# A change to a kernel

A Trainium2 kernel in raw Bass. Each change is traced through the code before it is run; then its result is given, and at the end why.

## The inputs

From the reference program:

~~~python
kernel_name = 'mk_gnn_resnorm_d4_gnn_r16_126f6d'
~~~

The reference program's inputs, by name, type and shape:

~~~text
x: float32 [6250, 128]
src: int32 [100000]
dst: int32 [100000]
L0_gnn_Wq: float32 [128, 128]
L0_gnn_Wk: float32 [128, 128]
L0_gnn_Wv: float32 [128, 128]
L0_gnn_Wo: float32 [128, 128]
L0_gnn_bo: float32 [128]
L0_gnn_W1: float32 [256, 128]
L0_gnn_b1: float32 [256]
L0_gnn_W2: float32 [128, 256]
L0_gnn_b2: float32 [128]
L0_gnn_bn1_w: float32 [128]
L0_gnn_bn1_b: float32 [128]
L0_gnn_bn2_w: float32 [128]
L0_gnn_bn2_b: float32 [128]
L1_gnn_Wq: float32 [128, 128]
L1_gnn_bq: float32 [128]
L1_gnn_Wk: float32 [128, 128]
L1_gnn_bk: float32 [128]
L1_gnn_Wv: float32 [128, 128]
L1_gnn_bv: float32 [128]
L1_gnn_Wskip: float32 [128, 128]
L1_gnn_bskip: float32 [128]
L1_gnn_Wbeta: float32 [384, 1]
L2_gnn_W1: float32 [128, 100]
L2_gnn_b1: float32 [100]
L2_gnn_W2: float32 [100, 100]
L2_gnn_b2: float32 [100]
L2_gnn_W3: float32 [100, 100]
L2_gnn_b3: float32 [100]
L2_gnn_W4: float32 [100, 128]
L2_gnn_b4: float32 [128]
L3_gnn_W1a: float32 [128, 256]
L3_gnn_b1a: float32 [256]
L3_gnn_W1b: float32 [256, 256]
L3_gnn_b1b: float32 [256]
L3_gnn_W2a: float32 [256, 256]
L3_gnn_b2a: float32 [256]
L3_gnn_W2b: float32 [256, 128]
L3_gnn_b2b: float32 [128]
~~~

## The kernel

This version passes the check below. Parts that the changes do not touch are left out, as marked.

~~~python
from contextlib import ExitStack
import concourse.bass as bass
from concourse import mybir
P = 128
NODES, EDGES, D = 6250, 100000, 128
BLOCKS = -(-NODES // P)
LAST = NODES - (BLOCKS - 1) * P
TILES = -(-EDGES // P)
GB = 7
GROUPS = BLOCKS // GB
GN = GB * P
HALF = 4
RINGS = 8
UNROLL = 2 * HALF
TURNS = -(-(TILES + BLOCKS - 1) // UNROLL)
STEPS = TURNS * UNROLL
# ... lines 17 to 22 left out
H1, C1 = 4, D // 4
HID = 100
A0 = D + H0 + 1
A1 = D + H1
# ... lines 27 to 41 left out
AX = mybir.AxisListType
ds = bass.ds
# ... lines 44 to 73 left out
class Memory:
    def __init__(self, nc, ctx):
# ... lines 76 to 87 left out
        self.small = sb("small", 512)
        self.eps = sb("eps", 1)
        self.mean_var, self.scale, self.shift = self.small[:, 360:362], self.small[:, 362:363], self.small[:, 363:364]
        self.norm = sb("norm", BLOCKS)
# ... lines 92 to 98 left out
        self.ps = ctx.enter_context(nc.psum_tensor("ps", [P, 8 * 512], F32))
        self.big = sb("big", BLOCKS * A0 + BLOCKS * D)[:, :]
    def shared(self, nc, ctx, tag=""):
# ... lines 102 to 109 left out
        arena = sb("arena", ARENA)
        self.used = 0
        def take(n, dt=F32):
# ... lines 113 to 116 left out
            assert self.used <= ARENA, self.used
            return part if dt == F32 else part.bitcast(dt)
        big = self.big
        self.sums = big
# ... lines 121 to 128 left out
        self.feat = take(BLOCKS * P)
        rows = take(UNROLL * 2 * D)
        after_rows = self.used
        self.rows = split(rows, UNROLL, 2 * D)
        self.hit = split(take(UNROLL * P), 2, HALF, P)
        self.hitT = split(take(UNROLL * P), 2, HALF, P)
        self.prod = take(HALF * D)
# ... lines 136 to 139 left out
        self.stage_a, self.stage_b = pair[:, 0:GN], pair[:, GN:2 * GN]
        self.stage_c = take(2 * GN)
        self.stage_d = rows[:, 0:2 * GN]
        self.local = take(COLS)
        self.src = take(COLS, I32)
        self.idx = take(UNROLL, I32)
        self.block = take(COLS, I32)
        self.pick0 = take(COLS)
        self.pick1 = take(COLS)
        self.dst_rows = take(COLS)
        ring = take(4 * HALF * 2 * D)
# ... lines 151 to 157 stand in the diff
        self.local16 = hits[:, half:half + COLS // 2].bitcast(F16)
        self.ident16 = hits[:, half + COLS // 2:half + COLS // 2 + P // 2].bitcast(BF16)
        self.used = 0
        self.rows_i = take(2 * COLS, I32)
        self.rows_f = take(2 * COLS)
        over = [big[:, k * WCOLS:(k + 1) * WCOLS] for k in range(4)] + [ring[:, 0:WCOLS], ring[:, WCOLS:2 * WCOLS], hits[:, 0:WCOLS]]
        assert 4 * WCOLS <= BLOCKS * A0
        self.wramp, self.wtile, self.window = over[0:3]
        self.wwork = over[3:6]
        self.wint = over[6].bitcast(I32)
        self.wints = [take(WCOLS, I32)]
        assert self.used <= BLOCKS * P
        self.used = after_rows
        self.wints += [take(WCOLS, I32) for _ in range(2)]
        assert self.used <= before_pair
# ... lines 173 to 178 left out
        self.spread, at = {}, 0
        spreads = SPREAD if again else SPREAD[:2]
        self.spreads = spread = sb("spread", sum(n for _, n in spreads))
        for name, n in spreads:
            self.spread[name] = spread[:, at:at + n]
# ... lines 184 to 187 left out
class Counting:
# ... lines 189 to 199 left out
        counted = sb("counted", 2 * HALF * WIDE, U8)
        self.counted = split(counted, 2, HALF, WIDE)
# ... lines 202 to 207 left out
    def load_to(self, engine, regs, c):
        engine.load(regs[:HALF], self.tables[0:1, ds(c * HALF, HALF)])
    def load_of(self, engine, regs, c):
        engine.load(regs[HALF:], self.tables[32:33, ds(c * HALF, HALF)])
# ... lines 212 to 221 left out
def count_place(dve, ct, c, r, first=0, last=WIDE):
# ... lines 223 to 261 left out
        self.block, self.flag = block, flag
# ... lines 263 to 288 left out
            def _(sp):
                for s in sems:
                    sp.sem_clear(s)
        self.block = self.ctx.enter_context(nc.Block())
# ... lines 293 to 297 left out
def copies(ap, axis, n):
    ap = ap.unsqueeze(axis)
    shape = list(ap.shape)
    shape[axis] = n
    return ap.broadcast_to(shape)
def group_rows(table, g):
    return table[ds(g * GN, GN), :].rearrange("(b p) f -> p b f", p=P)
# ... lines 305 to 307 left out
def wait(engine, sem, n):
    if not (isinstance(n, int) and n <= 0):
        engine.wait_ge(sem, n)
def registers(nc, engine, name, n=HALF):
# ... lines 312 to 346 left out
        def _(pool):
            pool.iota(ints[:, 0:COLS], [[1, COLS]], base=0, channel_multiplier=0).then_inc(made, 1)
            pool.iota(ints[:, COLS:COLS + ROWS], [[P, ROWS]], base=0, channel_multiplier=1).then_inc(made, 1)
            pool.memset(m.ones[:, :], 1.0).then_inc(made, 1)
# ... lines 351 to 438 left out
def hits(dve, m, h, first):
# ... lines 440 to 444 left out
        before = m.gathered_before
        m.gathered_before += 16 * TURNS
        @block.gpsimd
        def _(pool):
            gathers(pool, m, table, f, idx_copied, issued, free, gathered)
# ... lines 450 to 478 left out
def attend(nc, m, ct, adj, table):
    with Phase(nc, "at0", "used added hit_ready turned copied q_ready multiplied "
# ... lines 481 to 483 left out
        before = m.gathered4_before
        m.gathered4_before += 64 * (2 * TURNS // RINGS)
        raw = m.raw[:, :].rearrange("p (a n) -> p a n", a=2)
        summed = lambda k: m.ps[:, 256 * k:256 * k + A0]
        @block.sync
        def _(sp):
            regs = registers(nc, sp, "at0sp", 2 * HALF)
            for c in range(4):
                count_store(sp, ct, regs, adj, c, c)
            with sp.Fori(1, AT_GROUPS // 4) as i:
                for r in range(4):
                    count_store(sp, ct, regs, adj, 4 * i + r, r)
            for r in range(4):
                sp.wait_ge(ct.stored[r], 32 * (AT_GROUPS // 4))
        @block.gpsimd
        def _(pool):
            gathers4(pool, m, table, weighted, gathered, before)
# ... lines 501 to 571 left out
        def _(dve):
# ... lines 573 to 580 left out
            def half(i, j, h, r, c, first=False):
                rows = m.ring4[r].rearrange("p (k n) -> p k n", k=HALF)
                prod = m.prod[:, :].rearrange("p (k n) -> p k n", k=HALF)
# ... lines 584 to 650 left out
def score(nc, m, ct, adj, table, edge_values):
    with Phase(nc, "sc1", "free hit_ready turned copied q_ready multiplied reduced "
               + " ".join(f"kept{r}" for r in range(RINGS)), m.gathered4) as (
            block, free, hit_ready, turned, copied, q_ready, multiplied, reduced, *kept_gathered):
        before = m.gathered4_before
# ... lines 656 to 669 left out
        def _(pool):
            gathers4(pool, m, table, free, gathered, before)
# ... lines 672 to 741 left out
        def _(dve):
            prod = m.prod[:, :].rearrange("p (k n) -> p k n", k=HALF)
# ... lines 744 to 793 left out
def places_of_blocks(dve, m, ct, vec):
# ... lines 795 to 814 left out
    steps = lambda t: t[:, 0:STEPS].rearrange("p (j k) -> p j k", k=HALF)
# ... lines 816 to 827 left out
def sum_values(nc, m, ct, edge_values):
    with Phase(nc, "va1", "used made hot hit_ready weights_ready weighted evacuated closed read0 read1 read2 read3") as (
# ... lines 830 to 834 left out
        hit = [m.hit[:, 0], m.hit[:, 1], m.hitT[:, 0], m.hitT[:, 1]]
# ... lines 836 to 839 left out
        def _(sp):
            def load(j, r):
                wait(sp, weighted, j - 3)
                sp.dma_start(m.ring4[r].rearrange("p (k n) -> p k n", k=HALF)[:, :, 0:D],
                             edge_values[ds(j * P, P), :].rearrange("p (k f) -> p k f", k=HALF)).then_inc(read[r], 16)
# ... lines 845 to 861 left out
        def _(pe):
            regs = registers(nc, pe, "va1pe", 4 * PLACE)
            def load(j):
                pe.load(regs, ct.tables[0:1, ds(j * PLACE, 4 * PLACE)])
# ... lines 866 to 899 left out
        def _(act):
            regs = registers(nc, act, "va1act", 4 * PLACE)
            def load(j):
                act.load(regs, ct.tables[0:1, ds(j * PLACE, 4 * PLACE)])
            def convert(j, r):
                act.wait_ge(hot, j + 1)
                wait(act, used, j - 3)
                act.activation(hit[r], hit16[:, r].rearrange("p n k -> p k n"), ACT.Copy).then_inc(hit_ready, 1)
            def evacuate(j, r):
# ... lines 909 to 911 left out
                act.activation(m.sums[:, ds(to, TRIO_SUMS)], m.ps[:, ds(of, TRIO_SUMS)], ACT.Copy).then_inc(evacuated, 1)
# ... lines 913 to 927 left out
        def _(dve):
            def weigh(j, r):
                wait(dve, used, j - 3)
                dve.tensor_tensor(
                    msg[r][:, :, 0:D].rearrange("p k (n c) -> p k n c", c=C1),
                    m.ring4[r].rearrange("p (k n) -> p k n", k=HALF)[:, :, 0:D].rearrange("p k (n c) -> p k n c", c=C1),
                    copies(m.weight[:, ds(j * (HALF * H1), HALF * H1)].rearrange("p (k n) -> p k n", n=H1), 3, C1),
                    ALU.mult).then_inc(weighted, 1)
            def one_hots(j, r):
                wait(dve, hit_ready, j - 3)
                dve.tensor_tensor(hit16[:, r], ct.fours[:, 0:P, :], copies(local16[:, ds(j * HALF, HALF)], 1, P),
# ... lines 939 to 952 left out
def softmax_rows(nc, m, ct):
    with Phase(nc, "sr1", "turned copied placed taken vec") as (block, turned, copied, placed, taken, vec):
        by_step = m.score.rearrange("p (s h) -> p h s", h=H1)
        turned_scores = m.stage_c[:, 0:H1 * P]
        turned_picks = m.stage_a[:, 0:2 * P]
        @block.tensor
        def _(pe):
            for j in range(ROWS):
                c = slice(j * P, (j + 1) * P)
# ... lines 962 to 970 left out
                pe.matmul(m.bank(2 + j % 2), turned_picks[:, 0:P], turned_scores, start=True,
                          stop=(j == ROWS - 1)).then_inc(placed, 1)
                if j:
                    pe.matmul(m.bank(2 + (j - 1) % 2), turned_picks[:, P:2 * P], turned_scores,
                              start=False, stop=True).then_inc(placed, 1)
        @block.scalar
        def _(act):
            for j in range(ROWS):
                act.wait_ge(turned, j + 1)
                if j:
                    act.wait_ge(placed, 2 * j - 1)
                act.activation(turned_scores, m.bank(0), ACT.Copy).then_inc(copied, 1)
                act.activation(turned_picks, m.bank(1, 2 * P), ACT.Copy).then_inc(copied, 1)
        @block.vector
        def _(dve):
            places_of_blocks(dve, m, ct, vec)
            for j in range(ROWS):
# ... lines 988 to 995 stand in the diff
        carried = m.small[:, 128:128 + ROWS * 2 * H1].rearrange("p (j q h) -> p j q h", q=2, h=H1)
        row = lambda t, a=0: t[0:H1, a:a + COLS]
        last_max, first_max = row(m.stage_a), row(m.stage_b)
        first_dst, last_dst = row(m.stage_c), row(m.stage_c, COLS)
        flat = m.hit.rearrange("p a k n -> p (a k n)")
        flat_t = m.hitT.rearrange("p a k n -> p (a k n)")
# ... lines 1002 to 1007 stand in the diff
                    for to, q in ((m.fwd, 0), (m.bwd, 1)):
                        start = -BIG if starts is None else starts[:, j, q, h:h + 1]
                        if q == 0:
                            dve.tensor_tensor_scan(to[:, j, h, :], links[:, j, 0:P], m.srow[:, j, h, :], start,
                                                   ALU.add, ALU.max).then_inc(sem, 1)
                        else:
                            dve.tensor_tensor_scan(to[:, j, h, ::-1], links[:, j, P:0:-1], m.srow[:, j, h, ::-1], start,
                                                   ALU.add, ALU.max).then_inc(sem, 1)
        @block.vector
        def _(dve):
            dve.memset(links[:, :, 0:1], 0.0).then_inc(linked, 1)
            dve.memset(links[:, :, P:P + 1], 0.0).then_inc(linked, 1)
            dve.tensor_tensor(links[:, :, 1:P], dst[:, :, 1:P], dst[:, :, 0:P - 1], ALU.is_equal).then_inc(linked, 1)
            dve.wait_ge(linked, 3)
            dve.tensor_scalar(links[:, :, 1:P], links[:, :, 1:P], -1.0, BIG, ALU.add, ALU.mult).then_inc(linked, 1)
            dve.wait_ge(linked, 4)
            run(dve, None, first)
            dve.wait_ge(first, 2 * ROWS * H1)
            dve.tensor_copy(ends_of[:, :, 0, :], m.fwd[:, :, :, P - 1]).then_inc(ends, 1)
# ... lines 1027 to 1032 stand in the diff
            dve.wait_ge(rowed, 4)
            dve.memset(cont[:, 0:1], 0.0).then_inc(seven, 1)
            dve.tensor_tensor(cont[:, 1:COLS], first_dst[:, 1:COLS], last_dst[:, 0:COLS - 1], ALU.is_equal).then_inc(seven, 1)
            dve.tensor_tensor(single, first_dst, last_dst, ALU.is_equal).then_inc(seven, 1)
            dve.memset(backward[:, COLS - 1:COLS], 0.0).then_inc(seven, 1)
            dve.wait_ge(seven, 4)
            dve.tensor_tensor(onward, cont, single, ALU.mult).then_inc(seven, 1)
            dve.tensor_tensor(backward[:, 0:COLS - 1], cont[:, 1:COLS], single[:, 0:COLS - 1], ALU.mult).then_inc(seven, 1)
            dve.wait_ge(seven, 6)
            for t_, f_ in ((onward, onward), (backward, backward), (penalty, cont)):
                dve.tensor_scalar(t_, f_, -1.0, BIG, ALU.add, ALU.mult).then_inc(seven, 1)
            dve.wait_ge(seven, 9)
            dve.tensor_tensor_scan(onward, onward, last_max, -BIG, ALU.add, ALU.max).then_inc(chained, 1)
            dve.tensor_tensor_scan(backward[:, ::-1], backward[:, ::-1], first_max[:, ::-1], -BIG, ALU.add, ALU.max).then_inc(chained, 1)
            dve.wait_ge(chained, 2)
            dve.memset(last_max[:, 0:1], -BIG).then_inc(chained, 1)
# ... lines 1049 to 1054 stand in the diff
            run(dve, carried, second)
            dve.wait_ge(second, 2 * ROWS * H1)
            for j in range(ROWS):
                dve.tensor_tensor(m.fwd[:, j], m.fwd[:, j], m.bwd[:, j], ALU.max).then_inc(maxed, 1)
# ... lines 1059 to 1069 stand in the diff
                act.wait_ge(maxed, ROWS + j + 1)
                act.activation(m.srow[:, j], m.srow[:, j], ACT.Exp, scale=float(C1) ** -0.5).then_inc(exped, 1)
        @block.tensor
        def _(pe):
            pe.wait_ge(ends, 4)
            for q in range(4):
                for j in range(ROWS):
                    mm = pe.transpose(m.ps[0:H1, 1024 * q + j * P:1024 * q + (j + 1) * P], ends_of[:, j, q, :], m.ident[:, :])
                mm.then_inc(turned, 1)
            pe.wait_ge(chained, 6)
            pe.wait_ge(rowed, 4)
# ... lines 1081 to 1083 left out
            mm.then_inc(back, 1)
            for j in range(ROWS):
                pe.wait_ge(exped, j + 1)
# ... lines 1087 to 1093 left out
                mm.then_inc(drawn, 1)
CHUNKS = ((0, 512), (512, GN))
def blocks(ap, n=P):
    return ap.rearrange("p (b n) -> p b n", n=n)
def turn_blocks(pe, m, bank, of, rows=P):
    for b in range(GB):
        out = m.ps[0:rows, 512 * bank + b * P:512 * bank + (b + 1) * P]
        mm = pe.transpose(out, of[:, b * P:b * P + rows], m.ident[:, :])
    return mm
# ... lines 1103 to 1107 left out
def normalize(dve, m, at, to, stats, summing, root, rooted, inverted, step, g):
    six = m.small[:, 256:256 + 6 * GB].rearrange("p (b n) -> p b n", n=6)
    two = m.small[:, 304:304 + 2 * GB].rearrange("p (b n) -> p b n", n=2)
    std = m.small[:, 320:320 + GB]
    base = g * (2 * GB)
    for b in range(GB):
        dve.bn_stats(six[:, b, :], at[:, b * P:(b + 1) * P]).then_inc(stats, 1)
    dve.wait_ge(stats, base + GB)
    dve.sem_inc(summing, 1)
    for b in range(GB):
        dve.bn_aggr(two[:, b, :], six[:, b, :]).then_inc(stats, 1)
    dve.wait_ge(rooted, g + 1)
    dve.reciprocal(std, root).then_inc(inverted, 1)
    dve.wait_ge(inverted, g + 1)
    for b in range(GB):
        dve.tensor_scalar(to[:, b * P:(b + 1) * P], at[:, b * P:(b + 1) * P], two[:, b, 0:1], std[:, b:b + 1],
                          ALU.subtract, ALU.mult).then_inc(step, 1)
def take_roots(act, m, root, stats, rooted, g):
    two = m.small[:, 304:304 + 2 * GB].rearrange("p (b n) -> p b n", n=2)
    act.wait_ge(stats, g * (2 * GB) + 2 * GB)
    act.activation(root, two[:, :, 1], ACT.Sqrt, bias=m.eps[:, 0:1]).then_inc(rooted, 1)
def batch_stats(dve, m, stats, weight, bias, rooted, scaled):
    n, parts = 250, NODES // 250
    six = m.small[:, 0:6 * parts].rearrange("p (b n) -> p b n", n=6)
    for b in range(parts):
        dve.bn_stats(six[:, b, :], m.feat[:, b * n:(b + 1) * n]).then_inc(stats, 1)
    dve.wait_ge(stats, parts)
    dve.bn_aggr(m.mean_var, m.small[:, 0:6 * parts]).then_inc(stats, 1)
    dve.wait_ge(rooted, 1)
    dve.reciprocal(m.scale, m.scale).then_inc(scaled, 1)
    dve.wait_ge(scaled, 1)
    dve.tensor_tensor(m.scale, m.scale, weight, ALU.mult).then_inc(scaled, 1)
    dve.wait_ge(scaled, 2)
    dve.tensor_tensor(m.shift, m.mean_var[:, 0:1], m.scale, ALU.mult).then_inc(scaled, 1)
    dve.wait_ge(scaled, 3)
    dve.tensor_tensor(m.shift, bias, m.shift, ALU.subtract).then_inc(scaled, 1)
def batch_root(act, m, stats, rooted):
    act.wait_ge(stats, NODES // 250 + 1)
    act.activation(m.scale, m.mean_var[:, 1:2], ACT.Sqrt, bias=m.eps[:, 0:1]).then_inc(rooted, 1)
# ... lines 1147 to 1152 left out
        def _(sp):
            with sp.Fori(0, GROUPS) as g:
                sp.wait_ge(done, g + 1)
                sp.dma_start(m.stage_c[:, 0:GN], t["xT"][:, ds(g * GN, GN)]).then_inc(loaded, 16)
# ... lines 1157 to 1178 left out
        def _(pe):
            with pe.Fori(0, GROUPS) as g:
                pe.wait_ge(scaled_in, g + 1)
                turn_blocks(pe, m, 0, m.stage_a).then_inc(turned, 1)
                pe.wait_ge(copied, g + 1)
                feature_product(pe, m, 2, [(m.w["wo"][:, 0, :], m.stage_b)]).then_inc(out, 1)
        @block.scalar
        def _(act):
            with act.Fori(0, GROUPS) as g:
                act.wait_ge(turned, g + 1)
                act.activation(m.stage_b[:, :], m.ps[:, 0:GN], ACT.Copy).then_inc(copied, 1)
            act.wait_ge(degs, 1)
            act.activation(m.norm[:, :], deg, ACT.Sqrt).then_inc(rooted2, 1)
            batch_root(act, m, stats, rooted)
def feed_forward(nc, m):
    with Phase(nc, "ff0", "normed hidden relu0 relu1 out done stats rooted scaled") as (
# ... lines 1195 to 1197 left out
        def _(act):
            act.sem_inc(done, 1)
            with act.Fori(0, GROUPS) as g:
                act.wait_ge(done, g + 1)
                act.activation(m.stage_a[:, :], m.feat[:, ds(g * GN, GN)], ACT.Identity,
                               bias=m.shift, scale=m.scale).then_inc(normed, 1)
                act.wait_ge(hidden, g * 2 + 1)
                act.activation(act0, m.ps[:, 0:GN], ACT.Relu, bias=m.column["b1"][:, 0:1]).then_inc(relu0, 1)
            batch_root(act, m, stats, rooted)
        @block.tensor
        def _(pe):
            with pe.Fori(0, GROUPS) as g:
                pe.wait_ge(normed, g + 1)
                for o in range(2):
                    feature_product(pe, m, 2 * o, [(m.w["w1"][:, 0, o * P:(o + 1) * P], m.stage_a)]).then_inc(hidden, 1)
                pe.wait_ge(relu0, g + 1)
                pe.wait_ge(relu1, g + 1)
                feature_product(pe, m, 4, [(m.w["w2"][:, 0, :], act0), (m.w["w2"][:, 1, :], act1)]).then_inc(out, 1)
        @block.vector
        def _(dve):
            with dve.Fori(0, GROUPS) as g:
                dve.wait_ge(hidden, g * 2 + 2)
                dve.tensor_scalar(act1, m.ps[:, 1024:1024 + GN], m.column["b1"][:, 1:2], 0.0, ALU.add, ALU.max).then_inc(relu1, 1)
                dve.wait_ge(out, g + 1)
                dve.scalar_tensor_tensor(m.feat[:, ds(g * GN, GN)], m.ps[:, 2048:2048 + GN], m.column["b2"],
                                         m.stage_a[:, :], ALU.add, ALU.add).then_inc(done, 1)
            dve.wait_ge(done, GROUPS + 1)
            batch_stats(dve, m, stats, m.column["n2w"], m.column["n2b"], rooted, scaled)
def project1(nc, m, t, table, x_table):
    with Phase(nc, "pr1", "normed turned added stats summing rooted inverted lned turned2 copied2 projected "
# ... lines 1228 to 1230 left out
        before = m.stored_before
        m.stored_before += 16 * GROUPS
        root = m.small[:, 330:330 + GB]
        x = m.ring4[0][:, 0:GN]
        @block.sync
        def _(sp):
            for g in range(GROUPS):
                wait(sp, added, g)
                sp.dma_start(blocks(x), group_rows(t["x"], g)).then_inc(x_in, 16)
                sp.wait_ge(lned, g * GB + GB)
                sp.dma_start(group_rows(x_table, g), blocks(m.stage_b[:, :])).then_inc(kept, 16)
            sp.wait_ge(kept, 16 * (GROUPS + 1))
        @block.scalar
        def _(act):
            act.sem_inc(done, 1)
            with act.Fori(0, GROUPS) as g:
                act.wait_ge(done, g + 1)
                act.activation(m.stage_d[:, 0:GN], m.feat[:, ds(g * GN, GN)], ACT.Identity,
                               bias=m.shift, scale=m.scale).then_inc(normed, 1)
                take_roots(act, m, root, stats, rooted, g)
                act.wait_ge(turned2, g + 1)
                act.activation(m.stage_a[:, :], m.ps[:, 1024:1024 + GN], ACT.Copy).then_inc(copied2, 1)
# ... lines 1253 to 1255 left out
        def _(pe):
            pe.sem_inc(evened, 4)
            with pe.Fori(0, GROUPS) as g:
                pe.wait_ge(normed, g + 1)
                turn_blocks(pe, m, 0, m.stage_d).then_inc(turned, 1)
                pe.wait_ge(lned, g * GB + GB)
                turn_blocks(pe, m, 2, m.stage_b).then_inc(turned2, 1)
                pe.wait_ge(copied2, g + 1)
                for b in range(GB):
                    if b >= 4:
                        pe.wait_ge(evac, g * 3 * GB + 3 * (b - 3))
                    pe.matmul(m.bank(4 + b % 4), m.stage_a[:, b * P:(b + 1) * P], m.w["wqkvs"][:, 0, :],
                              start=True, stop=True).then_inc(projected, 1)
        @block.vector
        def _(dve):
            dve.sem_inc(kept, 16)
            with dve.Fori(0, GROUPS) as g:
                dve.wait_ge(turned, g + 1)
                dve.wait_ge(x_in, g * 16 + 16)
                dve.wait_ge(kept, g * 16 + 16)
                dve.tensor_tensor(m.stage_b[:, :], m.ps[:, 0:GN], x, ALU.add).then_inc(added, 1)
                dve.wait_ge(added, g + 1)
                normalize(dve, m, m.stage_b, m.stage_b, stats, summing, root, rooted, inverted, lned, g)
                bias = m.spread["bqkvs"]
                dve.wait_ge(stage_free, g + 1)
                for b in range(GB):
                    dve.wait_ge(projected, g * GB + b + 1)
                    ps = m.bank(4 + b % 4)
                    at = (g * GB + b) * D
                    dve.tensor_tensor(m.q[:, ds(at, D)], ps[:, 0:D], bias[:, 0:D], ALU.add).then_inc(evac, 1)
                    dve.tensor_tensor(m.stage_c[:, b * 2 * D:(b + 1) * 2 * D], ps[:, D:3 * D], bias[:, D:3 * D],
                                      ALU.add).then_inc(evac, 1)
                    dve.tensor_tensor(m.feat[:, ds(at, D)], ps[:, 3 * D:4 * D], bias[:, 3 * D:4 * D], ALU.add).then_inc(evac, 1)
        @block.gpsimd
        def _(pool):
            kv = blocks(m.stage_c[:, :], 2 * D)
            pool.sem_inc(stage_free, 1)
            with pool.Fori(0, GROUPS) as g:
                pool.wait_ge(evac, g * 3 * GB + 3 * GB)
                pool.dma_start(group_rows(table, g), kv).then_inc(stored, 16)
# ... lines 1296 to 1392 stand in the diff
        loaded, stored = (loaded0, loaded1), (stored0, stored1)
        xT, kv = (m.stage_a, m.stage_b), (m.stage_c, m.stage_d)
        dst_i, src_i = m.rows_i[:, 0:COLS], m.rows_i[:, COLS:2 * COLS]
        dst_f, src_f = m.rows_f[:, 0:COLS], m.rows_f[:, COLS:2 * COLS]
        q = WCOLS // 4
        two = m.wwork[0:2]
        a, b, c = m.wwork
        rank, first_i, first_f = m.small[:, 0:ROWS], m.small[:, 8:8 + ROWS].bitcast(I32), m.small[:, 16:16 + ROWS]
        ps4 = lambda k: m.ps[:, 2048 * k:2048 * (k + 1)].rearrange("p (n q) -> p n q", n=4)[:, :, 0:q]
        by4 = lambda x: x.rearrange("p (n q) -> p n q", n=4)
        @block.sync
        def _(sp):
            for to, name in ((dst_i, "dst"), (src_i, "src")):
                sp.dma_start(to.rearrange("p (j e) -> p j e", e=P),
                             t[name].rearrange("(j p) e -> p j e", p=P)).then_inc(rows_in, 16)
            def load(g):
                wait(sp, projected, (g - 1) * GB)
                sp.dma_start(xT[g % 2], t["xT"][:, g * GN:(g + 1) * GN]).then_inc(loaded[g % 2], 16)
            load(0)
            load(1)
            sp.wait_ge(rows_in, 32)
            for g in range(GROUPS):
                if g + 2 < GROUPS:
                    load(g + 2)
                sp.wait_ge(copied, (g + 1) * GB)
                sp.dma_start(group_rows(table, g), blocks(kv[g % 2], 2 * D)).then_inc(stored[g % 2], 16)
# ... lines 1419 to 1421 left out
        def _(act):
            for g in range(GROUPS):
                wait(act, stored[g % 2], 16 * (g // 2))
                for b in range(GB):
                    act.wait_ge(projected, g * GB + b + 1)
                    act.activation(m.q[:, (g * GB + b) * D:(g * GB + b + 1) * D], m.bank(b)[:, 0:D], ACT.Copy)
                    act.activation(kv[g % 2][:, b * 2 * D:(b + 1) * 2 * D], m.bank(b)[:, D:3 * D], ACT.Copy).then_inc(copied, 1)
        @block.gpsimd
        def _(pool):
            pool.iota(m.wint, [[1, WCOLS]], base=0, channel_multiplier=0).then_inc(made, 1)
            pool.memset(ct.slots[:, :], 0.0).then_inc(made, 1)
        @block.vector
        def _(dve):
            n = 0
            def then(op):
                nonlocal n
                n += 1
                op.then_inc(vec, 1)
                dve.wait_ge(vec, n)
# ... lines 1441 to 1447 left out
            then(dve.tensor_copy(ct.fours, copies(m.wramp[:, 0:WIDE], 2, HALF)))
            for j in range(ROWS):
                if j >= 2:
                    dve.wait_ge(counted, 4 * (j - 1))
                dve.tensor_scalar(two[j % 2], m.wramp, rank[:, j:j + 1], None, ALU.is_ge).then_inc(compared, 1)
            dve.wait_ge(counted, 4 * ROWS)
            then(dve.tensor_scalar(by4(m.wtile), ps4(0), -1.0, 0.0, ALU.add, ALU.max))
            for j in range(ROWS):
                if j >= 2:
                    dve.wait_ge(drawn, j - 1)
                dve.tensor_scalar(two[j % 2], m.wtile, m.tile_id[:, j:j + 1], None, ALU.is_equal).then_inc(picked, 1)
            then(dve.tensor_tensor(m.window, m.wramp, m.wtile, ALU.subtract))
            dve.wait_ge(drawn, ROWS)
# ... lines 1461 to 1473 left out
            first, second, third, fourth = (ct.tables[32 * k:32 * (k + 1), :] for k in range(4))
# ... lines 1475 to 1512 left out
        def _(pe):
# ... lines 1514 to 1518 left out
            for j in range(ROWS):
                pe.wait_ge(picked, j + 1)
                for k in range(8):
                    rows = (dst_f, src_f)[k // 4]
# ... lines 1523 to 1577 left out
        self.rest = m.big[:, 0:BLOCKS * P]
# ... lines 1579 to 1581 left out
        self.x_in = [sb(f"x_in{k}", CHUNK) for k in range(2)]
# ... lines 1583 to 1591 left out
        self.six = sb("dense_six", 6 * TRIO)[:, :].rearrange("p (b n) -> p b n", n=6)
        self.two = sb("dense_two", 2 * TRIO)[:, :].rearrange("p (b n) -> p b n", n=2)
        self.root, self.inverse = sb("dense_root", TRIO), sb("dense_inverse", TRIO)
        self.peak = sb("dense_peak", 2)
def dense(nc, m, d, t, tables, adj, out):
# ... lines 1597 to 1599 left out
    with Phase(nc, "de", names) as (
# ... lines 1601 to 1604 left out
        counts_in, norm_in, x_in = (counts_in0, counts_in1), (norm_in0, norm_in1), (x_in0, x_in1)
# ... lines 1606 to 1613 left out
        def group(k):
            return k * GROUP, min(GROUP, BLOCKS - k * GROUP)
# ... lines 1616 to 1635 left out
        def _(sp):
            def load(g):
                u, kind, b, n, e = item(g)
                wait(sp, by_act, (g - 1) * SHARE["a"])
                wait(sp, by_dve, (g - 1) * SHARE["d"])
                wait(sp, by_pool, (g - 1) * SHARE["p"])
                sp.dma_start(d.counts[g % 2][:, 0:n * SLOTS * WIDE].rearrange("p (b w) -> p b w", b=n),
                             adj[b * P:(b + n) * P, :].rearrange("(b p) w -> p b w", p=P)).then_inc(counts_in[g % 2], 16)
# ... lines 1644 to 1700 left out
        def _(pool):
            for g in range(total):
                for k, who in enumerate(SHARES):
                    if who == "p":
                        to, of = moving_pair(g, k)
                        wait(pool, eaten, g * len(SHARES) + k - MOVING + 1)
                        pool.wait_ge(whole, g + 1)
                        pool.tensor_copy(to, of).then_inc(by_pool, 1)
# ... lines 1709 to 1776 left out
        def _(act):
# ... lines 1778 to 1781 left out
            def step(g, k):
# ... lines 1783 to 1791 left out
                if kind in ("gin", "gin_right") and k == 5:
                    act.wait_ge(hidden, upto("hidden", e))
                    act.activation(d.b[:, 0:width], m.bank(2, width), ACT.Relu,
                                   bias=m.column["b1a" if kind == "gin" else "b2a"][:, 0:1]).then_inc(relu0, 1)
                if kind == "gin" and k == 12:
                    act.wait_ge(rowed, upto("rowed", e))
                    two = d.h[:, 0:2 * width].rearrange("p (b o f) -> p b o f", o=2, f=P)
# ... lines 1799 to 1827 left out
        def _(dve):
# ... lines 1829 to 1925 left out
            rows = d.rest[:, :].rearrange("p (b f) -> p b f", f=P)
# ... lines 1927 to 1971 left out
    def _(sp):
        with sp.Fori(0, GROUPS) as g:
            sp.wait_ge(placed, g + 1)
            if xed is not None:
                sp.wait_ge(xed, g + 1)
            sp.sem_inc(done, 1)
            sp.dma_start(group_rows(table, g), blocks(m.sums[:, ds(g * GN, GN)])[:, :, 0:f]).then_inc(stored, 16)
        sp.wait_ge(stored, 16 * GROUPS)
def gcn_step(nc, m, tag, weight, bias, f, table):
    with Phase(nc, tag, "scaled turned relued projected placed stored done") as (
            block, scaled, turned, relued, projected, placed, stored, done):
        @block.vector
        def _(dve):
            dve.sem_inc(done, 1)
            with dve.Fori(0, GROUPS) as g:
                s = blocks(m.sums[:, ds(g * GN, GN)])
                norm = m.norm[:, ds(g * GB, GB)]
# ... lines 1989 to 1995 left out
        def _(pe):
            with pe.Fori(0, GROUPS) as g:
                pe.wait_ge(scaled, g + 1)
                turn_blocks(pe, m, 0, m.stage_a, HID).then_inc(turned, 1)
                pe.wait_ge(relued, g + 1)
                for b in range(GB):
                    mm = pe.matmul(m.ps[:, 1024 + b * P:1024 + b * P + f], m.stage_b[0:HID, b * P:(b + 1) * P],
                                   weight[0:HID, 0, :], start=True, stop=True)
                mm.then_inc(projected, 1)
        @block.scalar
        def _(act):
            with act.Fori(0, GROUPS) as g:
                act.wait_ge(turned, g + 1)
                act.activation(m.stage_b[0:HID, :], m.ps[0:HID, 0:GN], ACT.Relu, bias=bias[0:HID, :]).then_inc(relued, 1)
        store_sums(block, m, table, f, placed, None, stored, done)
def gcn_end(nc, m, table):
    with Phase(nc, "ge2", "vec stats summing rooted inverted lned xed placed stored done") as (
            block, vec, stats, summing, rooted, inverted, lned, xed, placed, stored, done):
        root = m.small[:, 330:330 + GB]
        steps = 3
        @block.vector
        def _(dve):
            dve.sem_inc(done, 1)
            with dve.Fori(0, GROUPS) as g:
                a, b = m.stage_a[:, :], m.stage_b[:, :]
                after = lambda n: dve.wait_ge(vec, g * steps + n)
# ... lines 2022 to 2033 left out
        def _(act):
            with act.Fori(0, GROUPS) as g:
                take_roots(act, m, root, stats, rooted, g)
                act.wait_ge(lned, g * GB + GB)
                act.activation(m.x[:, ds(g * GN, GN)], m.stage_b[:, :], ACT.Copy).then_inc(xed, 1)
        @block.sync
        def _(sp):
            with sp.Fori(0, GROUPS) as g:
                sp.wait_ge(placed, g + 1)
                sp.wait_ge(xed, g + 1)
                sp.sem_inc(done, 1)
                sp.dma_start(group_rows(table, g), blocks(m.gin_sums[:, ds(g * GN, GN)])).then_inc(stored, 16)
            sp.wait_ge(stored, 16 * GROUPS)
# ... lines 2047 to 2051 left out
        def _(act):
            act.sem_inc(done, 1)
            with act.Fori(0, GROUPS) as g:
                act.wait_ge(done, g + 1)
                act.activation(m.stage_a[:, :], m.gin_sums[:, ds(g * GN, GN)], ACT.Copy).then_inc(staged, 1)
                act.wait_ge(turned, g + 1)
                act.activation(m.stage_b[:, :], m.ps[:, 0:GN], ACT.Copy).then_inc(copied, 1)
                act.wait_ge(hidden, g * 2 + 1)
                act.activation(act0, m.ps[:, 1024:1024 + GN], ACT.Relu, bias=m.column["b1a"][:, 0:1]).then_inc(relu0, 1)
# ... lines 2061 to 2089 left out
        def _(sp):
            with sp.Fori(0, GROUPS) as g:
                sp.wait_ge(placed, g + 1)
                sp.sem_inc(done, 1)
                sp.dma_start(group_rows(table, g), blocks(m.sums[:, ds(g * 2 * GN, 2 * GN)], 2 * D)).then_inc(stored, 16)
            sp.wait_ge(stored, 16 * GROUPS)
def gin_bank(m, b, n):
    return m.bank(6 + b % 2, n)
def gin_end(nc, m, out):
    with Phase(nc, "gf3", "staged turned copied0 copied1 hidden relu0 relu1 projected vec stats summing rooted inverted lned stored done") as (
            block, staged, turned, copied0, copied1, hidden, relu0, relu1, projected, vec, stats, summing, rooted, inverted,
            lned, stored, done):
        root = m.small[:, 330:330 + GB]
        steps = 2
# ... lines 2104 to 2176 left out
def program(nc, t, out):
    tables = {n: nc.dram_tensor(f"table_{n}", (BLOCKS * P, f), F32, kind="Internal").ap() for n, f in
              (("kv", 2 * D), ("kv1", 2 * D), ("h1", HID), ("h2", HID), ("h3", HID), ("h4", D), ("x", D), ("g", 2 * D), ("x0", D), ("x1", D))}
    edge_values = nc.dram_tensor("edge_values", (2 * TURNS * P, HALF * D), F32, kind="Internal").ap()
    tables["norm"] = nc.dram_tensor("table_norm", (BLOCKS, P), F32, kind="Internal").ap()
# ... lines 2182 to 2184 left out
        first = ExitStack()
# ... lines 2186 to 2189 left out
            def _(sp):
                for signal in ct.signals:
                    sp.sem_clear(signal)
# ... lines 2193 to 2207 left out
        Phase.flag = m.flag
# ... lines 2209 to 2222 left out
        Phase.flag = None
def kernel(**inputs):
# ... lines 2225 to 2237 left out
    spread = {"bqkvs": np.concatenate([g1["bq"], g1["bk"], g1["bv"], g1["bskip"]]),
# ... lines 2239 to 2259 left out
~~~

## The check

Each version is built for the chip and then run in the instruction-level simulator with its race detector on. The run must end, and the outputs must be finite and agree with the reference within bounds. A version can fail by a data race, a semaphore race, a deadlock, NaN or inf, wrong values, a read of memory that it has not written, or a refusal by the build. The simulator fills memory that was never written with NaN and refuses most reads of bytes that still belong to an earlier tile.

## Change 1, to the kernel above

~~~diff
--- before.py
+++ after.py
@@ -151,7 +151,12 @@
         n = HALF * 2 * D
         after = rows[:, 0:n], rows[:, n:2 * n], pair[:, 0:n], self.stage_c[:, 0:n]
         self.ring4 = ([ring[:, k * n:(k + 1) * n] for k in range(4)] + list(after))[:RINGS]
+        self.beta_of_sum, self.beta_of_skip = rows[:, 2 * n - 2 * D:2 * n - D], rows[:, 2 * n - D:2 * n]
+        assert 2 * GN <= 2 * n - 2 * D and HALF * A1 <= n - 2 * D
+        self.skip_logit = self.small[:, 400:400 + BLOCKS]
+        self.feat_scratch = self.hit.rearrange("p a k n -> p (a k n)")[:, 0:GN]
         hits = take(4 * HALF * P)
+        self.hits = hits
         self.hit4 = split(hits, 4, HALF, P)
         half = 2 * HALF * P
         self.hit16 = split(hits[:, 0:half].bitcast(BF16), 4, P, HALF)
@@ -988,8 +993,8 @@
                 dve.wait_ge(placed, min(2 * (j + 2) - 1, 2 * ROWS - 1))
                 dve.tensor_copy(m.srow[:, j], m.bank(2 + j % 2).rearrange("p (h e) -> p h e", h=H1)).then_inc(taken, 1)
 def softmax_weights(nc, m):
-    with Phase(nc, "sw1", "linked first ends turned rowed seven chained back backed second maxed exped drawn stored") as (
-            block, linked, first, ends, turned, rowed, seven, chained, back, backed, second, maxed, exped, drawn, stored):
+    with Phase(nc, "sw1", "linked first ends turned rowed seven chained back backed second maxed exped drawn stored betaed skipped parted") as (
+            block, linked, first, ends, turned, rowed, seven, chained, back, backed, second, maxed, exped, drawn, stored, betaed, skipped, parted):
         links = m.x_scratch
         dst = m.dst_rows[:, :].rearrange("p (j e) -> p j e", e=P)
         ends_of = m.small[:, 0:ROWS * 4 * H1].rearrange("p (j q h) -> p j q h", q=4, h=H1)
@@ -1002,6 +1007,11 @@
         flat_m = m.msg.rearrange("p a k n -> p (a k n)")
         cont, single = row(m.stage_d), row(m.stage_d, COLS)
         onward, backward, penalty = row(flat), row(flat_t), row(flat_m)
+        by_skip = [m.ring4[k][:, 0:GN] for k in range(4)] + [m.hits[:, 0:GN], m.hits[:, GN:2 * GN], m.src.bitcast(F32)]
+        def part_logits(dve, groups):
+            for g in groups:
+                dve.wait_ge(skipped, g + 1)
+                dve.tensor_reduce(m.skip_logit[:, g * GB:(g + 1) * GB], blocks(by_skip[g]), AX.X, ALU.add).then_inc(parted, 1)
         def run(dve, starts, sem):
             for j in range(ROWS):
                 for h in range(H1):
@@ -1027,6 +1037,7 @@
             dve.tensor_copy(ends_of[:, :, 1, :], m.bwd[:, :, :, 0]).then_inc(ends, 1)
             dve.tensor_copy(ends_of[:, :, 2, :], copies(dst[:, :, 0], 2, H1)).then_inc(ends, 1)
             dve.tensor_copy(ends_of[:, :, 3, :], copies(dst[:, :, P - 1], 2, H1)).then_inc(ends, 1)
+            part_logits(dve, range(0, 2))
             for q, to in enumerate((last_max, first_max, first_dst, last_dst)):
                 dve.wait_ge(turned, q + 1)
                 dve.tensor_copy(to, m.ps[0:H1, 1024 * q:1024 * q + COLS]).then_inc(rowed, 1)
@@ -1049,6 +1060,7 @@
             dve.memset(first_max[:, COLS - 1:COLS], -BIG).then_inc(chained, 1)
             dve.tensor_tensor(last_max[:, 1:COLS], onward[:, 0:COLS - 1], penalty[:, 1:COLS], ALU.add).then_inc(chained, 1)
             dve.tensor_tensor(first_max[:, 0:COLS - 1], backward[:, 1:COLS], penalty[:, 1:COLS], ALU.add).then_inc(chained, 1)
+            part_logits(dve, range(2, 4))
             dve.wait_ge(back, 1)
             dve.tensor_copy(m.small[:, 128:128 + ROWS * 2 * H1], m.ps[:, 0:ROWS * 2 * H1]).then_inc(backed, 1)
             dve.wait_ge(backed, 1)
@@ -1059,11 +1071,21 @@
             for j in range(ROWS):
                 dve.wait_ge(maxed, j + 1)
                 dve.tensor_tensor(m.srow[:, j], m.srow[:, j], m.fwd[:, j], ALU.subtract).then_inc(maxed, 1)
+            part_logits(dve, range(4, GROUPS))
             for j in range(ROWS):
                 dve.wait_ge(drawn, j + 1)
                 dve.wait_ge(maxed, 2 * ROWS)
                 dve.tensor_copy(m.weight[:, j * P * H1:(j + 1) * P * H1].rearrange("p (s h) -> p h s", h=H1),
                                 m.bank(1 + j % 2).rearrange("p (h s) -> p h s", h=H1)).then_inc(stored, 1)
+        @block.gpsimd
+        def _(pool):
+            wbeta = m.spread["wbeta"]
+            pool.tensor_tensor(m.beta_of_sum, wbeta[:, 0:D], wbeta[:, 2 * D:3 * D], ALU.add).then_inc(betaed, 1)
+            pool.tensor_tensor(m.beta_of_skip, wbeta[:, D:2 * D], wbeta[:, 2 * D:3 * D], ALU.subtract).then_inc(betaed, 1)
+            pool.wait_ge(betaed, 2)
+            for g in range(GROUPS):
+                pool.tensor_tensor(blocks(by_skip[g]), blocks(m.feat[:, g * GN:(g + 1) * GN]), copies(m.beta_of_skip, 1, GB),
+                                   ALU.mult).then_inc(skipped, 1)
         @block.scalar
         def _(act):
             for j in range(ROWS):
@@ -1296,97 +1318,144 @@
                 pool.wait_ge(stored, before + g * 16 + 16)
                 pool.sem_inc(stage_free, 1)
 def skip_gate(nc, m, table, x_before, x_table):
-    with Phase(nc, "sg1", "vec gate stats summing rooted inverted lned turned copied xed projected placed stored x_in") as (
-            block, vec, gate, stats, summing, rooted, inverted, lned, turned, copied, xed, projected, placed, stored, x_in):
-        root = m.small[:, 330:330 + GB]
+    with Phase(nc, "sg1", "floored inverse scaled weighed summed logged gate apart xadded gated mixed stats aggregated rooted inverted "
+               "lned turned copied xed0 xed1 projected placed stored x_in0 x_in1") as (
+            block, floored, inverse, scaled, weighed, summed, logged, gate, apart, xadded, gated, mixed, stats, aggregated, rooted,
+            inverted, lned, turned, copied, xed0, xed1, projected, placed, stored, x_in0, x_in1):
+        xed, x_in = (xed0, xed1), (x_in0, x_in1)
         z = blocks(m.small[:, 200:200 + GB * H1], H1)
-        logit, beta = m.small[:, 340:340 + GB], m.small[:, 350:350 + GB]
-        wbeta = m.spread["wbeta"]
-        steps = 11
-        x = m.ring4[0][:, 0:GN]
+        logit, beta = [m.small[:, k:k + GB] for k in (340, 370)], [m.small[:, k:k + GB] for k in (350, 380)]
+        six = m.small[:, 256:256 + 6 * GB].rearrange("p (b n) -> p b n", n=6)
+        two = m.small[:, 304:304 + 2 * GB].rearrange("p (b n) -> p b n", n=2)
+        std, root = m.small[:, 320:320 + GB], m.small[:, 330:330 + GB]
+        out = [m.stage_a, m.stage_b]
+        rest = [m.ring4[k][:, 0:GN] for k in (0, 1)]
+        apart_of = [m.ring4[k][:, 0:GN] for k in (2, 3)]
+        x = [m.stage_c[:, k * GN:(k + 1) * GN] for k in range(2)]
+        scratch = m.feat_scratch
+        skip = [m.feat[:, g * GN:(g + 1) * GN] for g in range(GROUPS)]
         @block.sync
         def _(sp):
+            def load(g):
+                wait(sp, mixed, g - 1)
+                sp.dma_start(blocks(x[g % 2]), group_rows(x_before, g)).then_inc(x_in[g % 2], 16)
             def store(g):
                 sp.wait_ge(placed, g + 1)
                 sp.dma_start(group_rows(table, g), blocks(m.sums[:, g * GN:(g + 1) * GN])[:, :, 0:HID]).then_inc(stored, 16)
+            load(0)
+            load(1)
             for g in range(GROUPS):
-                if g:
-                    sp.wait_ge(vec, (g - 1) * steps + 2 + 9)
-                sp.dma_start(blocks(x), group_rows(x_before, g)).then_inc(x_in, 16)
+                if g + 2 < GROUPS:
+                    load(g + 2)
+                sp.wait_ge(lned, (g + 1) * GB)
+                sp.dma_start(group_rows(x_table, g), blocks(out[g % 2])).then_inc(xed[g % 2], 16)
                 if g:
                     store(g - 1)
-                sp.wait_ge(lned, g * GB + GB)
-                sp.dma_start(group_rows(x_table, g), blocks(m.stage_b[:, :])).then_inc(xed, 16)
             store(GROUPS - 1)
             sp.wait_ge(stored, 16 * GROUPS)
-            sp.wait_ge(xed, 16 * GROUPS)
+            for k in range(2):
+                sp.wait_ge(xed[k], 16 * ((GROUPS + 1 - k) // 2))
+        @block.gpsimd
+        def _(pool):
+            for g in range(GROUPS):
+                r = g % 2
+                pool.wait_ge(scaled, g + 1)
+                wait(pool, mixed, g - 1)
+                pool.tensor_tensor(apart_of[r], skip[g], rest[r], ALU.subtract).then_inc(apart, 1)
+                pool.wait_ge(x_in[r], 16 * (g // 2 + 1))
+                pool.tensor_tensor(x[r], rest[r], x[r], ALU.add).then_inc(xadded, 1)
         @block.vector
         def _(dve):
-            dve.tensor_tensor(m.prod[:, 0:D], wbeta[:, 0:D], wbeta[:, 2 * D:3 * D], ALU.add).then_inc(vec, 1)
-            dve.tensor_tensor(m.prod[:, D:2 * D], wbeta[:, D:2 * D], wbeta[:, 2 * D:3 * D], ALU.subtract).then_inc(vec, 1)
+            def logits(g):
+                r = g % 2
+                s = blocks(m.sums[:, g * (GB * A1):(g + 1) * (GB * A1)], A1)
+                wait(dve, scaled, g)
+                dve.tensor_scalar(z, s[:, :, D:A1], 1e-16, None, ALU.max).then_inc(floored, 1)
+                dve.wait_ge(floored, g + 1)
+                dve.reciprocal(z, z).then_inc(inverse, 1)
+                dve.wait_ge(inverse, g + 1)
+                wait(dve, apart, g - 1)
+                wait(dve, xadded, g - 1)
+                dve.tensor_tensor(blocks(rest[r]).rearrange("p b (n c) -> p b n c", c=C1),
+                                  s[:, :, 0:D].rearrange("p b (n c) -> p b n c", c=C1), copies(z, 3, C1), ALU.mult).then_inc(scaled, 1)
+                dve.wait_ge(scaled, g + 1)
+                wait(dve, summed, g)
+                dve.tensor_tensor(blocks(scratch), blocks(rest[r]), copies(m.beta_of_sum, 1, GB), ALU.mult).then_inc(weighed, 1)
+                dve.wait_ge(weighed, g + 1)
+                dve.tensor_reduce(logit[r], blocks(scratch), AX.X, ALU.add).then_inc(summed, 1)
+                dve.wait_ge(summed, g + 1)
+                wait(dve, gate, g - 1)
+                dve.tensor_tensor(logit[r], logit[r], m.skip_logit[:, g * GB:(g + 1) * GB], ALU.add).then_inc(logged, 1)
+            def mix(g):
+                r = g % 2
+                dve.wait_ge(gate, g + 1)
+                dve.wait_ge(apart, g + 1)
+                dve.tensor_tensor(blocks(apart_of[r]), blocks(apart_of[r]), copies(beta[r], 2, P), ALU.mult).then_inc(gated, 1)
+                dve.wait_ge(gated, g + 1)
+                dve.wait_ge(xadded, g + 1)
+                wait(dve, xed[r], 16 * (g // 2))
+                wait(dve, turned, g - 1)
+                dve.tensor_tensor(out[r], apart_of[r], x[r], ALU.add).then_inc(mixed, 1)
+                dve.wait_ge(mixed, g + 1)
+                wait(dve, rooted, g)
+                for b in range(GB):
+                    op = dve.bn_stats(six[:, b, :], out[r][:, b * P:(b + 1) * P])
+                op.then_inc(stats, 1)
+                dve.wait_ge(stats, g + 1)
+                wait(dve, lned, g * GB)
+                for b in range(GB):
+                    op = dve.bn_aggr(two[:, b, :], six[:, b, :])
+                op.then_inc(aggregated, 1)
+            def norm(g):
+                r = g % 2
+                dve.wait_ge(rooted, g + 1)
+                dve.reciprocal(std, root).then_inc(inverted, 1)
+                dve.wait_ge(inverted, g + 1)
+                for b in range(GB):
+                    c = slice(b * P, (b + 1) * P)
+                    dve.tensor_scalar(out[r][:, c], out[r][:, c], two[:, b, 0:1], std[:, b:b + 1],
+                                      ALU.subtract, ALU.mult).then_inc(lned, 1)
             def place(g):
                 dve.wait_ge(projected, g + 1)
-                dve.tensor_tensor(blocks(m.sums[:, ds(g * GN, GN)])[:, :, 0:HID], blocks(m.ps[:, 1024:1024 + GN])[:, :, 0:HID],
-                                  copies(m.norm[:, ds(g * GB, GB)], 2, HID), ALU.mult).then_inc(placed, 1)
-            def group(g):
-                s = blocks(m.sums[:, ds(g * (GB * A1), GB * A1)], A1)
-                skip = m.feat[:, ds(g * GN, GN)]
-                a, b, c = m.stage_a[:, :], m.stage_b[:, :], m.stage_c[:, 0:GN]
-                after = lambda n: dve.wait_ge(vec, g * steps + 2 + n)
-                after(0)
-                wait(dve, turned, g)
-                wait(dve, xed, g * 16)
-                dve.tensor_scalar(z, s[:, :, D:A1], 1e-16, None, ALU.max).then_inc(vec, 1)
-                after(1)
-                dve.reciprocal(z, z).then_inc(vec, 1)
-                after(2)
-                dve.tensor_tensor(blocks(a).rearrange("p b (n c) -> p b n c", c=C1),
-                                  s[:, :, 0:D].rearrange("p b (n c) -> p b n c", c=C1), copies(z, 3, C1), ALU.mult).then_inc(vec, 1)
-                dve.tensor_tensor(blocks(b), blocks(skip), copies(m.prod[:, D:2 * D], 1, GB), ALU.mult).then_inc(vec, 1)
-                after(4)
-                dve.tensor_tensor(blocks(c), blocks(a), copies(m.prod[:, 0:D], 1, GB), ALU.mult).then_inc(vec, 1)
-                after(5)
-                dve.tensor_tensor(b, b, c, ALU.add).then_inc(vec, 1)
-                if not (isinstance(g, int) and g == 0):
+                dve.tensor_tensor(blocks(m.sums[:, g * GN:(g + 1) * GN])[:, :, 0:HID], blocks(m.ps[:, 1024:1024 + GN])[:, :, 0:HID],
+                                  copies(m.norm[:, g * GB:(g + 1) * GB], 2, HID), ALU.mult).then_inc(placed, 1)
+            logits(0)
+            for g in range(GROUPS):
+                if g + 1 < GROUPS:
+                    logits(g + 1)
+                mix(g)
+                if g:
                     place(g - 1)
-                after(6)
-                dve.tensor_reduce(logit, blocks(b), AX.X, ALU.add).then_inc(vec, 1)
-                dve.tensor_tensor(c, skip, a, ALU.subtract).then_inc(vec, 1)
-                after(8)
-                dve.wait_ge(x_in, g * 16 + 16)
-                dve.tensor_tensor(a, a, x, ALU.add).then_inc(vec, 1)
-                dve.wait_ge(gate, g + 1)
-                dve.tensor_tensor(blocks(c), blocks(c), copies(beta, 2, P), ALU.mult).then_inc(vec, 1)
-                after(10)
-                dve.tensor_tensor(b, c, a, ALU.add).then_inc(vec, 1)
-                after(11)
-                normalize(dve, m, m.stage_b, m.stage_b, stats, summing, root, rooted, inverted, lned, g)
-            group(0)
-            with dve.Fori(1, GROUPS) as g:
-                group(g)
+                norm(g)
             place(GROUPS - 1)
         @block.scalar
         def _(act):
-            with act.Fori(0, GROUPS) as g:
-                act.wait_ge(vec, g * steps + 2 + 7)
-                act.activation(beta, logit, ACT.Sigmoid).then_inc(gate, 1)
-                take_roots(act, m, root, stats, rooted, g)
+            def open_gate(g):
+                act.wait_ge(logged, g + 1)
+                wait(act, gated, g - 1)
+                act.activation(beta[g % 2], logit[g % 2], ACT.Sigmoid).then_inc(gate, 1)
+            open_gate(0)
+            for g in range(GROUPS):
+                if g + 1 < GROUPS:
+                    open_gate(g + 1)
+                act.wait_ge(aggregated, g + 1)
+                wait(act, inverted, g)
+                act.activation(root, two[:, :, 1], ACT.Sqrt, bias=m.eps[:, 0:1]).then_inc(rooted, 1)
                 act.wait_ge(turned, g + 1)
+                wait(act, projected, g)
                 act.activation(m.stage_d[:, 0:GN], m.ps[:, 0:GN], ACT.Copy).then_inc(copied, 1)
         @block.tensor
         def _(pe):
-            def group(g):
-                pe.wait_ge(lned, g * GB + GB)
-                turn_blocks(pe, m, 0, m.stage_b).then_inc(turned, 1)
+            for g in range(GROUPS):
+                pe.wait_ge(lned, (g + 1) * GB)
+                wait(pe, copied, g)
+                turn_blocks(pe, m, 0, out[g % 2]).then_inc(turned, 1)
                 pe.wait_ge(copied, g + 1)
                 wait(pe, placed, g)
                 for b in range(GB):
                     mm = pe.matmul(m.ps[:, 1024 + b * P:1024 + b * P + HID], m.stage_d[:, b * P:(b + 1) * P],
                                    m.w["g1"][:, 0, :], start=True, stop=True)
                 mm.then_inc(projected, 1)
-            group(0)
-            with pe.Fori(1, GROUPS) as g:
-                group(g)
 def plan_windows(nc, m, ct, t, table):
     with Phase(nc, "pw", "rows_in made vec compared counted picked drawn taken loaded0 loaded1 projected copied stored0 stored1") as (
             block, rows_in, made, vec, compared, counted, picked, drawn, taken, loaded0, loaded1, projected, copied, stored0, stored1):
~~~

### Trace

**Step 1. Hunks.**
- Memory: adds `beta_of_sum` and `beta_of_skip` (tail of `rows`), `skip_logit` (`small` 400 up), `feat_scratch` (over `hit`) and the name `hits`.
- softmax_weights header: adds semaphores betaed, skipped, parted.
- `by_skip` and `part_logits`: products in ring4[0..3], two slices of hits, and `src`; sums go to `skip_logit`.
- Three DVE calls: groups 0-1, 2-3, 4-6.
- New Pool block: beta vectors, then seven products of `feat`.
- skip_gate: rewritten for five engines with two-slot buffers, 25 semaphores, PSUM banks 0-3, unrolled loops.

**Step 2. Sizes.** BLOCKS=49, GB=7, GROUPS=7, GN=896, n=4*2*128=1024, rows=2048. `beta_of_sum` is rows 1792:1920 and `beta_of_skip` is 1920:2048. `stage_d` is rows 0:1792, so softmax_weights' `cont` and `single` end at 1792. The assertions read 1792<=1792 and 4*132=528<=768; both hold. `skip_logit` is small 400:449 of 512. Printed small users include ends_of 0:112, carried 128:184, z 200:228, six 256:298, two 304:318, std 320:327, root 330:337, logit 340:347 and 370:377, beta 350:357 and 380:387, batch values 360:364. None of these overlap. `hit` holds 1024 columns, so a scratch of 896 fits.

**Step 3. Do the betas survive sum_values?** They sit at columns 768:1024 of ring4[5]. The printed loads fill only ring4[r] for the four `read` slots. The local `msg` is defined in a left-out line; the assertion on HALF*A1 says 528 columns at the base of each slot, which leaves 768 up intact. This rests partly on that assertion.

**Step 4. Are the by_skip homes free in softmax_weights?** Ring slots 0-3 are disjoint from rows, pair and stage_c. hits slices 0:896 and 896:1792 fit in 2048. The second covers local16 (from 1024) and ident16, if COLS is 896. sum_values owns a `made` semaphore and writes a hit16 of its own, not `m.hit16`; where local16 is filled is left out. `src` is COLS int32; with ROWS=7, COLS=896=GN, so blocks() divides. Later readers of src are not printed: attend and score gather before this phase, sum_values reads `edge_values`. The places of fwd, bwd, srow, weight and x_scratch are left out too. No printed line conflicts.

**Step 5. Ordering in softmax_weights.** Pool issues two beta ops and `pool.wait_ge(betaed, 2)` precedes the first use. For group 0, DVE waits skipped>=1, for group 3 skipped>=4, for group 6 skipped>=7. Each product has its own buffer, so no slot is reused. Pool waits on nobody but itself, so the calls cannot cycle. `feat` is only read here. Pool operands are all SBUF. The result is consumed two phases later; `parted` has no waiter. The unpacking adds three names on both sides.

**Step 6. logits(g).** z is rewritten after scaled>=g. rest[r] is rewritten after apart>=g-1 and xadded>=g-1, which are exactly Pool's reads of group g-2. scratch is rewritten after summed>=g. Question: `tensor_reduce(logit[r])` comes before `wait(dve, gate, g - 1)`; may ACT still be reading logit[r] from group g-2? For g=2, logits(2) runs in trip 1, after mix(0), which waited gate>=1. For g=6 it follows mix(4), with gate>=5. The later wait is redundant and the write is safe.

**Step 7. Pool.** g=0: scaled>=1, writes apart_of[0]; x_in0>=16, adds into x[0]. g=2: mixed>=1, so mix(0) has finished reading both apart_of[0] and x[0]; x_in0>=32. g=6: mixed>=5, x_in0>=64. load(g) waits mixed>=g-1: load(2) needs mixed 1, load(6) needs mixed 5, so the DMA cannot overwrite an x slot in use. Two loads on one x_in semaphore are never in flight together, since mixed implies xadded, which implies the earlier x_in wait.

**Step 8. mix and norm.** gated waits gate and apart at g+1. out[r] is written after xed[r]>=16*(g//2) (g=2: 16, g=6: 48) and turned>=g-1, covering the DMA and PE reads of group g-2. bn_stats waits mixed and rooted>=g; rooted(g-1) followed aggregated>=g, so six has been read. bn_aggr waits lned>=7g, so two and std are no longer read. Only the last bn_stats and bn_aggr carry an increment: does that cover the first six? The Trainium skill, in "PSUM — Partial Sum Buffer", calls the VectorE queue strict FIFO and says engine-attached updates fire at completion. The last op's increment therefore follows the others, if completion is in FIFO order as it implies. ACT's plan_windows pair leans on the same ordering, but that is another engine; a small doubt stays.

**Step 9. ACT and PE.** beta[r] is rewritten after gated>=g-1. root is rewritten after inverted>=g. stage_d is rewritten after projected>=g. PE overwrites banks 0-1 after copied>=g and banks 2-3 after placed>=g. Meanwhile ACT reads only banks 0-1 and DVE only 2-3. During transposes of group g, ACT's copy g-1 is complete; during matmuls, place(g-1) is complete. No two engines meet on a bank.

**Step 10. Does place damage later sums?** place(g-1) writes up to 896g and runs after logits(g+1). Its range touches attention groups no later than g-1 (group g starts at 924g), all read. place(6) comes after everything. store(g-1) reads only its own 896 columns after placed>=g.

**Step 11. Deadlock walk.** Trip 0: logits 0 and 1 give logged 2; ACT opens gates 0 and 1; Pool gives apart and xadded 1; mix(0); aggregated 1; rooted 1; lned 7. Trip 1: logits(2) needs apart 1; mix(1) needs Pool group 1, ready; place(0) needs projected 1, from PE and ACT group 0, whose needs are met; norm(1). Trip 3: mix(3) needs xed1>=16, issued by SP after lned 14, and load(3) after mixed 2; SP's store(0) needs placed 1, already given. Trip 6: no logits; place(5), norm(6), place(6) with projected 7. SP ends with xed0 64 (four groups), xed1 (7+1-1)//2=3 so 48, stored 112. No cycle. Header and unpack both list 25 semaphores.

**Step 12. Arithmetic.** The old logit was sum(skip*(w1-w2) + a*(w0+w2)). The new one adds the two sums separately. out is beta*(skip-a)+(a+x), as before. Eps, floor and scale are unchanged, so only rounding moves.

**Step 13. Weighing.** No printed line yields a fault. The riskiest new access is the early write of logit[r] beside ACT's read, closed by mix's `dve.wait_ge(gate, g + 1)`. What remains open is unseen aliasing: by_skip against fwd, bwd or x_scratch, and later readers of src or local16. If it failed, a data race from the first or wrong values from the second would be the likely form. The forecast is a pass.

Verdict before the run: it passes the check (chance of passing: 82 in 100).

### Result

The version passed the check. It also gave the right result on a Trainium2 chip.

## Why change 1 passed

A near version failed with a data race:

~~~text
RaceCondition: Single-core race (core 0)
READ(arena) without proper synchronization with prior op WRITE(arena) that updates sg1_x_in0 to 32, but this READ only waited on sg1_x_in0 >= 16 since its last clear or decrement (7 increments before that are not counted). The prior op is SDMA packets on HWDGE queue of SP (qSPDynamicHW) engines 0,1,2,3,4,5,6,7,8,9,10,11,12,13,14,15 (#1249 on engine 0).
[cut]
~~~

From that version to this one:

~~~diff
--- before.py
+++ after.py
@@ -1338,5 +1338,5 @@
         def _(sp):
             def load(g):
-                wait(sp, xadded, g - 1)
+                wait(sp, mixed, g - 1)
                 sp.dma_start(blocks(x[g % 2]), group_rows(x_before, g)).then_inc(x_in[g % 2], 16)
             def store(g):
~~~

The easiest place to break is the reuse of the two `x` slots in skip_gate. Pool's `pool.tensor_tensor(x[r], rest[r], x[r], ALU.add)` consumes the loaded block but leaves its sum in the same slot. DVE reads that slot later, in `dve.tensor_tensor(out[r], apart_of[r], x[r], ALU.add).then_inc(mixed, 1)`. The slot is therefore free at `mixed`, not at `xadded`.

The kernel has `wait(sp, mixed, g - 1)` in `load(g)`. load(2) waits for mixed>=1, so mix(0) has finished with x[0]. load(6) waits for mixed>=5, so mix(4) has.

The near version waited on `xadded` instead. load(2) could then start after Pool's first add, while mix(0) had still to read x[0]. The message fits: a DMA on SP's queue that takes `sg1_x_in0` to 32 is load(2), and the READ had only 16 behind it. The message names no reading instruction. It is likely DVE's add in mix(0), which inherits x_in0>=16 through `dve.wait_ge(xadded, g + 1)`.

The rule comes from the message and the code: a DMA write must be ordered after the last read of the old contents, including a read of a result stored in place. The pass on the chip is reported; the near version on a chip is not run.

The trace in hindsight. The forecast was right. Step 7 decided it: it closed the `x` slots with "mixed>=1, so mix(0) has finished reading both apart_of[0] and x[0]" and carried the same wait to load(6) at mixed 5, which is what the near version lacks. Step 13 named logit[r] as the riskiest access, while the near run points at `x`. Step 3 rested partly on an assertion with `msg` left out, and step 4 on left-out homes of fwd, bwd, srow, weight and later uses of src and local16. The pass settles these for the checked run. It also removes the doubt in step 8 that one increment on the last of seven bn_stats or bn_aggr might be refused by the checker.

To carry over. When a load into a double-buffered slot is moved ahead and another engine updates that slot in place, check that the load waits for the last reader of the updated value, not for the in-place update.
